# Rescheduling the Wq head sums and first self-attention projection around tile 1, across the SP, PE, DVE and Pool streams

A Trainium2 kernel in raw Bass, reviewed for correctness before it was run.

## The reference

~~~python
import numpy as np
import jax
import jax.numpy as jnp
def _softmax(x, axis=-1):
    return jax.nn.softmax(x, axis=axis)
def _gelu(x):
    return jax.nn.gelu(x, approximate=True)
def _silu(x):
    return jax.nn.silu(x)
def _sigmoid(x):
    return jax.nn.sigmoid(x)
def _layernorm(x, axis=-1, eps=1e-05):
    m = jnp.mean(x, axis=axis, keepdims=True)
    v = jnp.var(x, axis=axis, keepdims=True)
    return (x - m) / jnp.sqrt(v + eps)
def _scatter_add(tgt, idx, src, axis=0):
    return tgt.at[idx].add(src)
def _segment_sum(src, seg, n):
    return jax.ops.segment_sum(src, seg, n)
kernel_name = 'mk_perceiver_d1_seqx_r2_d7e19f'
def setup_inputs(seed: int=0):
    np.random.seed(seed)
    _w = jnp.asarray
    def _rec_inputs():
        import jax
        import jax.numpy as jnp
        _rk = jax.random.key(seed)
        x = -7.109e-05 + 0.9999 * jax.random.normal(jax.random.fold_in(_rk, 1), (64, 32, 2048), jnp.float32)
        _lenS = 32 - jax.random.randint(jax.random.fold_in(_rk, 7), (64,), 0, max(1, 32 // 4) + 1, jnp.int32)
        _lenS2 = 257 - jax.random.randint(jax.random.fold_in(_rk, 8), (64,), 0, max(1, 257 // 4) + 1, jnp.int32)
        _ctx_4096P = jax.random.normal(jax.random.fold_in(_rk, 11), (64, 16, 2048), jnp.float32)
        _ctx_4096c = jax.random.dirichlet(jax.random.fold_in(_rk, 511), 0.3 * jnp.ones((16,), jnp.float32), (64, 257))
        _ctx_4096t = jnp.einsum('bsk,bkd->bsd', _ctx_4096c, _ctx_4096P)
        _ctx_4096t = _ctx_4096t * jax.lax.rsqrt(jnp.mean(jnp.square(_ctx_4096t)) + 1e-12) * 0.953939
        ctx_4096 = -0.00010331 + 0.999899 * (_ctx_4096t + 0.3 * jax.random.normal(jax.random.fold_in(_rk, 611), (64, 257, 2048), jnp.float32))
        return (x, ctx_4096)
    x, ctx_4096 = _rec_inputs()
    def _L0_xattn_setup():
        import jax, jax.numpy as jnp
        import numpy as np
        key = jax.random.key(seed)
        k1, k2 = jax.random.split(key)
        B, Lq, Lk, D = (16, 512, 1024, 2048)
        query = jax.random.normal(k1, (B, Lq, D), dtype=jnp.float32)
        key_t = jax.random.normal(k2, (B, Lk, D), dtype=jnp.float32)
        return {'query': query, 'key': key_t}
    _L0_xattn_all = _L0_xattn_setup()
    _L0_xattn_in = {k: v for k, v in _L0_xattn_all.items() if k in ()}
    del _L0_xattn_all
    def _L0_attn_setup():
        import jax, jax.numpy as jnp
        import numpy as np
        EMB_DIM = 2048
        N_HEADS = 32
        QKV_DIM = EMB_DIM // N_HEADS
        B, S = (4, 2048)
        key = jax.random.key(seed)
        ks = jax.random.split(key, 7)
        std = 1.0 / np.sqrt(EMB_DIM)
        x = jax.random.normal(ks[0], (B, S, EMB_DIM), dtype=jnp.float32)
        Wq = jax.random.normal(ks[1], (EMB_DIM, QKV_DIM, N_HEADS), dtype=jnp.float32) * std
        bq = jnp.zeros((QKV_DIM, N_HEADS), dtype=jnp.float32)
        Wk = jax.random.normal(ks[2], (EMB_DIM, QKV_DIM, 1), dtype=jnp.float32) * std
        bk = jnp.zeros((QKV_DIM, 1), dtype=jnp.float32)
        Wv = jax.random.normal(ks[3], (EMB_DIM, QKV_DIM, 1), dtype=jnp.float32) * std
        bv = jnp.zeros((QKV_DIM, 1), dtype=jnp.float32)
        return {'x': x, 'Wq': Wq, 'bq': bq, 'Wk': Wk, 'bk': bk, 'Wv': Wv, 'bv': bv}
    _L0_attn_all = _L0_attn_setup()
    _L0_attn_in = {k: v for k, v in _L0_attn_all.items() if k in ('Wq', 'bq', 'Wk', 'bk', 'Wv', 'bv')}
    del _L0_attn_all
    def _L0_ffn_setup():
        import jax, jax.numpy as jnp
        import numpy as np
        OUT, IN, GROUP = (2048, 2048, 32)
        NGROUPS = OUT * IN // GROUP
        key = jax.random.key(seed)
        k1, k2, k3, k4 = jax.random.split(key, 4)
        x = jax.random.normal(k1, (4, 1024, IN), dtype=jnp.float32)
        weight_q3 = jax.random.randint(k2, (NGROUPS, GROUP), 0, 8, dtype=jnp.int32)
        ranges = jnp.sort(jax.random.normal(k3, (NGROUPS, 2), dtype=jnp.float32), axis=-1)
        weight_ranges = ranges.astype(jnp.float16)
        bias = jax.random.normal(k4, (OUT,), dtype=jnp.float16)
        return {'x': x, 'weight_q3': weight_q3, 'weight_ranges': weight_ranges, 'bias': bias}
    _L0_ffn_all = _L0_ffn_setup()
    _L0_ffn_in = {k: v for k, v in _L0_ffn_all.items() if k in ('weight_q3', 'weight_ranges', 'bias')}
    del _L0_ffn_all
    return {'x': x, 'ctx_4096': ctx_4096, 'L0_attn_Wq': _L0_attn_in['Wq'], 'L0_attn_bq': _L0_attn_in['bq'], 'L0_attn_Wk': _L0_attn_in['Wk'], 'L0_attn_bk': _L0_attn_in['bk'], 'L0_attn_Wv': _L0_attn_in['Wv'], 'L0_attn_bv': _L0_attn_in['bv'], 'L0_ffn_weight_q3': _L0_ffn_in['weight_q3'], 'L0_ffn_weight_ranges': _L0_ffn_in['weight_ranges'], 'L0_ffn_bias': _L0_ffn_in['bias']}
def reference(x, ctx_4096, L0_attn_Wq, L0_attn_bq, L0_attn_Wk, L0_attn_bk, L0_attn_Wv, L0_attn_bv, L0_ffn_weight_q3, L0_ffn_weight_ranges, L0_ffn_bias):
    import jax
    import jax.numpy as jnp
    def _L0_xattn_ref(query, key):
        import jax, jax.numpy as jnp
        import numpy as np
        a = jnp.einsum('bqd,bkd->bqk', query, key)
        e = jax.nn.softmax(a, axis=-1)
        c = jnp.einsum('bqk,bkd->bqd', e, key)
        return c
    def _L0_attn_ref(x, Wq, bq, Wk, bk, Wv, bv):
        import jax, jax.numpy as jnp
        import numpy as np
        EMB_DIM = 2048
        N_HEADS = 32
        QKV_DIM = EMB_DIM // N_HEADS
        B, S = (4, 2048)
        q = jnp.einsum('bsD,Ddh->bsdh', x, Wq) + bq
        k = (jnp.einsum('bsD,Ddh->bsdh', x, Wk) + bk)[..., 0]
        v = (jnp.einsum('bsD,Ddh->bsdh', x, Wv) + bv)[..., 0]
        qkv_dim = q.shape[-2]
        n_heads = q.shape[-1]
        scale = 1.0 / jnp.sqrt(jnp.asarray(qkv_dim, dtype=q.dtype))
        scores = jnp.einsum('bsdh,bse->bsde', q, k) * scale
        p = jax.nn.softmax(scores, axis=-1)
        o = jnp.einsum('bsde,bse->bsd', p, v)
        out = jnp.broadcast_to(o[..., None], o.shape + (n_heads,))
        return out.reshape(x.shape[:-1] + (qkv_dim * n_heads,))
    def _L0_ffn_ref(x, weight_q3, weight_ranges, bias):
        import jax, jax.numpy as jnp
        import numpy as np
        OUT, IN, GROUP = (2048, 2048, 32)
        NGROUPS = OUT * IN // GROUP
        r = weight_ranges.astype(jnp.float32)
        x_min = r[:, 0:1]
        x_max = r[:, 1:2]
        w = weight_q3.astype(jnp.float32) / 7.0 * (x_max - x_min) + x_min
        w = w.reshape(OUT, IN)
        out = jnp.einsum('bsi,oi->bso', x, w) + bias.astype(jnp.float32)
        return out
    x = x + _L0_xattn_ref(_layernorm(x, axis=-1), ctx_4096)
    x = x + _L0_attn_ref(_layernorm(x, axis=-1), L0_attn_Wq, L0_attn_bq, L0_attn_Wk, L0_attn_bk, L0_attn_Wv, L0_attn_bv)
    x = x + _L0_ffn_ref(_layernorm(x, axis=-1), L0_ffn_weight_q3, L0_ffn_weight_ranges, L0_ffn_bias)
    return x
_drawn_inputs = setup_inputs
def setup_inputs(seed=0):
    import zlib
    import numpy as np
    out = dict(_drawn_inputs(seed))
    spreads = {'L0_attn_bq': (0.0, 0.1), 'L0_attn_bk': (0.0, 0.1), 'L0_attn_bv': (0.0, 0.1)}
    factors = {}
    for name, (base, spread) in spreads.items():
        noise = np.random.default_rng([zlib.crc32(name.encode()), seed]).standard_normal(out[name].shape)
        drawn = base * np.exp(spread * noise) if base else spread * noise
        out[name] = jnp.asarray(drawn.astype(out[name].dtype))
    for name, factor in factors.items():
        out[name] = (out[name] * factor).astype(out[name].dtype)
    return out
~~~

## The kernel before

This version passed the check below.

Parts that the change does not touch are left out, as marked.

~~~python
from contextlib import ExitStack
import concourse.bass as bass
from concourse import mybir
F32 = mybir.dt.float32
F16 = mybir.dt.float16
BF16 = mybir.dt.bfloat16
I32 = mybir.dt.int32
NS = 4
LEVELS = 7.0
ALU = mybir.AluOpType
ACT = mybir.ActivationFunctionType
AX = mybir.AxisListType
P = 128
EPS = 1e-5
LO = 2048.0
class Shared:
    def __init__(self, xa, x2, last, row_slots, xb, w_low_last, prod, w_high_last, keysT, w_high_2, xn1T, step_of, least_of, rng,
                 qkv, top, den, num, rden, o, q_rows, ranges, rng_loaded, rows_loaded, range_step, ranges_ready,
                 scaled, w_ready):
        self.xa, self.x2 = xa, x2
        self.last, self.row_slots = last, row_slots
        self.xb, self.w_low_last = xb, w_low_last
# ... lines 23 to 30 left out
def wait(eng, sem, value):
    if isinstance(value, int) and value <= 0:
        return
    eng.wait_ge(sem, value)
def pass_by(eng, passed):
    eng.sem_inc(passed, 1)
def at(eng, value):
    return value if isinstance(value, int) else eng.snap(value)
def late(i, turns):
    return not isinstance(i, int) or i >= turns
def chain(eng, sem, base):
    state = [0]
# ... lines 43 to 47 left out
def build(nc, x, ctx_kv, Wq, bq, Wk, bk, Wv, bv, q3, ranges, bias, out):
    B, Q, D = x.shape
    K = ctx_kv.shape[1]
    DH, H = Wq.shape[1], Wq.shape[2]
    NB = P // Q
    NT = B // NB
    DC = D // P
    KC = K // P
    DB = D // 512
    CPB = 512 // P
    NW = 3 * DH
    GROUP = q3.shape[1]
    G = D // GROUP
    assert K == KC * P + 1 and D == DH * H and NT % 2 == 0
    x_tok = x.rearrange("b q d -> (b q) d")
    out_tok = out.rearrange("b q d -> (b q) d")
    x2_dram = nc.dram_tensor("x2_scratch", (B * Q, D), F32).ap()
    with ExitStack() as ctx:
        def sb(name, shape, dt):
            return ctx.enter_context(nc.sbuf_tensor(name, shape, dt))
        def sem(name):
            return ctx.enter_context(nc.semaphore(name))
# ... lines 70 to 72 left out
        OT = D // P
# ... lines 74 to 76 left out
        prod = sb("prod", [P, 2 * D], F32)
        xn1T = sb("xn1T", [P, DC, P], F32)
        keysT = sb("keysT", [P, 2 * D], F32)
        steps = xn1T[:].rearrange("p c n -> p (c n)")
        shared = Shared(
            xa=xa, x2=xa,
            last=last, row_slots=[last[:, n, :] for n in range(2)] + [keysT[:, n * D:(n + 1) * D] for n in range(2)],
            xb=xb, w_low_last=xb[:].rearrange("p a d -> p (a d)").bitcast(F16)
                               .rearrange("p (c n) -> p c n", n=512),
            prod=prod[:].rearrange("p (s q k) -> p s q k", s=NS, k=DH),
            w_high_last=prod[:].bitcast(F16).rearrange("p (c n) -> p c n", n=512),
            keysT=keysT[:], w_high_2=keysT[:].bitcast(F16).rearrange("p (c n) -> p c n", n=512),
# ... lines 89 to 106 left out
        attention(nc, ident, consts, consts_ready, x_tok, ctx_kv, Wq, bq, Wk, bk, Wv, bv, x2_dram, shared,
                  NT, NB, Q, D, DC, KC, DB, CPB, DH, H, NW, GROUP, G)
        feed_forward(nc, ident, consts, x2_dram, bias, out_tok, shared, NT, D, DC, DB, CPB, DH, H, GROUP, G)
EARLY_ROWS = 8
def row_slot(t):
# ... lines 112 to 130 left out
    link(nc.gpsimd.tensor_tensor(y, v, minus_half, ALU.pow))
    link(nc.gpsimd.tensor_tensor(a, y, y, ALU.mult))
    link(nc.gpsimd.tensor_tensor(a, a, v, ALU.mult))
    link(nc.gpsimd.tensor_tensor(a, a, minus_half, ALU.mult))
    link(nc.gpsimd.tensor_tensor(a, a, three_halves, ALU.add))
    link(nc.gpsimd.tensor_tensor(r, y, a, ALU.mult))
    link(nc.gpsimd.tensor_tensor(a, stats[:, 0:1], r, ALU.mult))
    return nc.gpsimd.tensor_tensor(nb, a, minus_one, ALU.mult)
NORM_LINKS = 8
NORM_CONSTS = (-0.5, EPS, 1.5, -1.0)
CONSTS_READY = 6
def attention(nc, ident, consts, consts_ready, x_tok, ctx_kv, Wq, bq, Wk, bk, Wv, bv, x2_dram, shared,
              NT, NB, Q, D, DC, KC, DB, CPB, DH, H, NW, GROUP, G):
    SCALE = float(DH) ** -0.5
    DS = DH // NS
    K0 = KC * P
    WRING = 3
    XN2_PAIR = 4
    PROJECT_AT = 8
    PV_ORDER = tuple(range(1, DB)) + (0,)
    EXP_AFTER = (1, 3, 5, 7)
    W_EARLY = 3
    with ExitStack() as ctx:
        def sb(name, shape, dt=F32):
            return ctx.enter_context(nc.sbuf_tensor(name, shape, dt))
        def psum(name, shape):
            return ctx.enter_context(nc.psum_tensor(name, shape, F32))
        def sem(name):
            return ctx.enter_context(nc.semaphore(name))
        xa, xb, xn1T, last, prod = shared.xa, shared.xb, shared.xn1T, shared.last, shared.prod
        qkv, top, den, num, rden, o = shared.qkv, shared.top, shared.den, shared.num, shared.rden, shared.o
        keys = sb("keys", [P, DB + 1, NB, KC, 512])
        xn = sb("xn", [P, D])
        xn2T = sb("xn2T", [P, DC, P])
        keysT = shared.keysT.rearrange("p (r b k) -> p r b k", b=NB, k=K0)
        wqkv = sb("wqkv", [P, DC, NW])
        bias_qkv = sb("bias_qkv", [P, NW])
        wstage = [xb[:, 1, :]] + [prod[:, 2 * h:2 * h + 2].rearrange("p s q k -> p (s q k)")
                                         for h in range(2)]
        junk = sb("junk", [P, D], BF16)
        probs = sb("probs", [P, K0])
        probsT = sb("probsT", [P, KC, P])
        bn1 = sb("bn1", [P, DB, 6])
# ... lines 174 to 188 left out
        keys_loaded = [sem(f"keys_loaded{n}") for n in range(DB + 1)]
        w_loaded = [sem(f"w_loaded{n}") for n in range(WRING)]
        small_loaded = sem("small_loaded")
        wkv_loaded = sem("wkv_loaded")
        w_summed = sem("w_summed")
        bank_full = [sem(f"bank_full{n}") for n in range(4)]
        bank_emptied = [sem(f"bank_emptied{n}") for n in range(4)]
# ... lines 196 to 233 left out
        def xn1_use(i):
            return 1 if isinstance(i, int) and i == 0 else i * 10
        def pair_use(i, j):
            if isinstance(i, int) and i == 0:
                return j + 2
            return i * 10 + (j + 1 if j < XN2_PAIR else j + 2)
        def xn2_use(i):
            return i * 10 + (XN2_PAIR + 1) if not isinstance(i, int) or i < NT else i * 10
        def tiles(eng, tile):
            tile(0, 0)
# ... lines 244 to 251 left out
        def slot(d, p):
            return DB if d == 0 and p == 1 else d
        def keys_landed(i, p, d):
            return landed(i, p) * NB if d == 0 else (i + 1) * (16 * NB)
        block = ctx.enter_context(nc.Block())
        @block.sync
        def _(sp):
# ... lines 259 to 283 left out
                    wait(sp, pv_filled, i * DB + (n + 1 - DB))
                    pass_by(sp, sp_passed)
                    load_block(i, p, d, batch)
            def store_x2(m, p):
                row0 = at(sp, m * P)
                wait(sp, x2_ready, m + 1)
                sp.dma_start(x2_dram[bass.ds(row0, P), :], xb[:, p, :]).then_inc(x2_stored[p], 16)
            load_x(0, 0)
            load_first(0, 0)
            load_others(0, 0)
            load_last(0, 0)
            load_x(1, 1)
            load_last(1, 1)
            load_first(1, 1)
            def tile(i, p):
                if late(i, 2):
                    store_x2(i - 2, p)
                if not isinstance(i, int) or i + 1 < NT:
                    load_others(i + 1, 1 - p)
                if not isinstance(i, int) or i + 2 < NT:
                    load_x(i + 2, p, freed=i + 1)
                    load_last(i + 2, p)
                    load_first(i + 2, p)
            tiles(sp, tile)
            sp.wait_ge(residual_ready, NT - 1)
            sp.dma_start(shared.rng, shared.ranges).then_inc(shared.rng_loaded, 16)
            sp.dma_start(last[:, 0, :].bitcast(I32), shared.q_rows[0]).then_inc(shared.rows_loaded[0], 16)
            sp.wait_ge(residual_ready, NT)
            sp.dma_start(last[:, 1, :].bitcast(I32), shared.q_rows[1]).then_inc(shared.rows_loaded[1], 16)
            sp.wait_ge(chunk_scored, NT * DC)
            for t in (2, 3):
                sp.dma_start(shared.row_slots[t].bitcast(I32), shared.q_rows[t]).then_inc(shared.rows_loaded[t], 16)
            for p in range(2):
                sp.wait_ge(x2_stored[p], 16 * (NT // 2 - 1))
        @block.tensor
        def _(pe):
            def turn(n, s, blocks):
                wait(pe, bank_emptied[s], n - 1)
                for j, block_in in enumerate(blocks):
                    mm = nc.tensor.transpose(bank[s][:, j * P:(j + 1) * P], block_in, ident[:])
                mm.then_inc(bank_full[s], 1)
            def turn_tokens(n, source):
                for u in range(4):
                    turn(n, u, [source[:, (4 * u + j) * P:(4 * u + j + 1) * P] for j in range(4)])
            def turn_chunk(i, p, c):
                block_slot = slot(c // CPB, p)
                if c % CPB == 0:
                    pe.wait_ge(keys_loaded[block_slot], keys_landed(i, p, c // CPB))
                for h in range(2):
                    turn(pair_use(i, c // 2), 2 * (c % 2) + h,
                         [keys[:, block_slot, 2 * h + b, kc, (c % CPB) * P:(c % CPB + 1) * P]
                          for b in range(2) for kc in range(KC)])
            def score_chunk(i, c):
                if c == 0:
                    wait(pe, probsT_read, i)
                if c % 4 == 0:
                    pe.wait_ge(bank_emptied[c // 4], xn1_use(i))
                for h in range(2):
                    pe.wait_ge(bank_emptied[2 * (c % 2) + h], pair_use(i, c // 2))
                for b in range(NB):
                    mm = nc.tensor.matmul(scores[b * Q:(b + 1) * Q, 0:K0], xn1T[:, c, b * Q:(b + 1) * Q],
                                          keysT[:, c % 4, b, :], start=(c == 0), stop=(c == DC - 1))
                mm.then_inc(chunk_scored, 1)
            def project(i):
                wait(pe, qkv_read, i - 1)
                for u in range(4):
                    pe.wait_ge(bank_emptied[u], xn2_use(i))
                for c in range(DC):
                    mm = nc.tensor.matmul(qkv_sums[:, 0:NW], xn2T[:, c, :], wqkv[:, c, :],
                                          start=(c == 0), stop=(c == DC - 1))
                mm.then_inc(qkv_done, 1)
            def turn_xn1(i):
                pe.wait_ge(xn1_ready, i + 1)
                turn_tokens(xn1_use(i), xn)
            def turn_ahead(i, p):
                turn_xn1(i)
                turn_chunk(i, p, 0)
                turn_chunk(i, p, 1)
            def tile(i, p):
                for c in range(DC):
                    if c + 2 < DC:
                        turn_chunk(i, p, c + 2)
                    if c + 2 == 2 * XN2_PAIR - 1 and late(i, 1):
                        pe.wait_ge(xn2_ready, i)
                        turn_tokens(xn2_use(i), xn)
                    if c == PROJECT_AT and late(i, 2):
                        project(i)
                    score_chunk(i, c)
                if isinstance(i, int) and i == 1:
                    pe.wait_ge(w_summed, DC)
                    pe.wait_ge(wkv_loaded, 32)
                    project(i)
                if not isinstance(i, int) or i + 1 < NT:
                    turn_ahead(i + 1, 1 - p)
                pe.wait_ge(probs_ready, (i + 1) * 2)
                for kc in range(KC):
                    mm = nc.tensor.transpose(scores[:, kc * P:(kc + 1) * P], probs[:, kc * P:(kc + 1) * P],
                                             ident[:])
                mm.then_inc(probsT_done, 1)
                pe.wait_ge(probsT_read, i + 1)
                for n, d in enumerate(PV_ORDER):
                    wait(pe, pv_emptied, i * DB + (n - 1))
                    for kc in range(KC):
                        for b in range(NB):
                            mm = nc.tensor.matmul(pvb[n % 2][b * Q:(b + 1) * Q, :],
                                                  probsT[:, kc, b * Q:(b + 1) * Q],
                                                  keys[:, slot(d, p), b, kc, :],
                                                  start=(kc == 0), stop=(kc == KC - 1))
                    mm.then_inc(pv_filled, 1)
            pe.wait_ge(consts_ready, CONSTS_READY)
            turn_ahead(0, 0)
            tiles(pe, tile)
            pe.wait_ge(xn2_ready, NT)
            turn_tokens(xn2_use(NT), xn)
            project(NT)
        @block.scalar
        def _(act):
            def empty(n, s, target):
                act.wait_ge(bank_full[s], n)
                nc.scalar.copy(target, bank[s][:]).then_inc(bank_emptied[s], 1)
            def empty_tokens(n, target):
                for u in range(4):
                    empty(n, u, target[:, 4 * u:4 * u + 4, :].rearrange("p c n -> p (c n)"))
            def exp_slice(m, s):
                act.wait_ge(prod_ready, m * NS + (s + 1))
                nc.scalar.activation(prod[:, s], prod[:, s], ACT.Exp, scale=SCALE).then_inc(exp_ready, 1)
            def empty_chunk(i, c):
                wait(act, chunk_scored, i * DC + (c - 3))
                for h in range(2):
                    empty(pair_use(i, c // 2), 2 * (c % 2) + h,
                          keysT[:, c % 4, 2 * h:2 * h + 2, :].rearrange("p b k -> p (b k)"))
            def tile(i, p):
                for c in range(DC):
                    if c >= 2:
                        empty_chunk(i, c)
                    if c == 2 * XN2_PAIR - 1 and late(i, 1):
                        empty_tokens(xn2_use(i), xn2T)
                    if c in EXP_AFTER and late(i, 2):
                        exp_slice(i - 2, EXP_AFTER.index(c))
                act.wait_ge(negmax_ready, i + 1)
# ... lines 424 to 426 left out
                nc.scalar.activation(row[:, 3:4], s_last[:, p:p + 1], ACT.Exp, bias=row[:, 1:2]).then_inc(probs_ready, 1)
                if not isinstance(i, int) or i + 1 < NT:
                    empty_tokens(xn1_use(i + 1), xn1T)
                act.wait_ge(probsT_done, i + 1)
                nc.scalar.copy(probsT[:].rearrange("p c n -> p (c n)"), scores[:, 0:K0]).then_inc(probsT_read, 1)
                if not isinstance(i, int) or i + 1 < NT:
                    empty_chunk(i + 1, 0)
                    empty_chunk(i + 1, 1)
# ... lines 435 to 437 left out
            tiles(act, tile)
            for s in range(NS):
                exp_slice(NT - 2, s)
            empty_tokens(xn2_use(NT), xn2T)
        @block.vector
        def _(dve):
# ... lines 444 to 451 left out
            def normalise(i, factors_ready, xn_ready, target, source, factors):
                dve.wait_ge(factors_ready, i + 1)
                nc.vector.tensor_scalar(target, source, factors[:, 3:4], factors[:, 4:5], ALU.mult,
                                        ALU.add).then_inc(xn_ready, 1)
            def qkv_out(i, p):
                q, k = qkv[:, p, 0:DH], qkv[:, p, DH:2 * DH]
                dve.wait_ge(qkv_done, i)
# ... lines 459 to 467 left out
            def sum_probs(m, s):
                dve.wait_ge(exp_ready, m * NS + (s + 1))
                nc.vector.tensor_reduce(den[:, s * DS:(s + 1) * DS], prod[:, s], AX.X,
                                        ALU.add).then_inc(den_ready, 1)
            def sum_weighted(m, s):
                dve.wait_ge(weighted_ready, m * NS + (s + 1))
                nc.vector.tensor_reduce(num[:, s * DS:(s + 1) * DS], prod[:, s], AX.X,
                                        ALU.add).then_inc(num_ready, 1)
            def finish_self(m):
                dve.wait_ge(den_ready, m * NS + NS)
                nc.vector.reciprocal(rden[:], den[:]).then_inc(rden_step, 1)
                dve.wait_ge(rden_step, m + 1)
                dve.wait_ge(num_ready, m * NS + NS)
                nc.vector.tensor_tensor(o[:], num[:], rden[:], ALU.mult).then_inc(o_ready, 1)
            def sum_heads(c):
                dve.wait_ge(w_loaded[c % WRING], 16 * (c // WRING + 1))
                nc.vector.tensor_reduce(wqkv[:, c, 0:DH],
                                        wstage[c % WRING].rearrange("p (d h) -> p d h", h=H),
                                        AX.X, ALU.add).then_inc(w_summed, 1)
            def score_last(i, p):
                dve.wait_ge(last_loaded[p], i * (8 * NB) + (16 - 8 * p) * NB)
# ... lines 489 to 492 left out
            def tile(i, p):
                link = chain(dve, softmax_step, i * 4)
                more = not isinstance(i, int) or i + 1 < NT
                if isinstance(i, int) and i == 1:
                    for c in range(W_EARLY):
                        sum_heads(c)
                if late(i, 2):
                    sum_probs(i - 2, 0)
                    sum_probs(i - 2, 1)
                    sum_weighted(i - 2, 0)
                    sum_probs(i - 2, 2)
                    sum_weighted(i - 2, 1)
                    sum_probs(i - 2, 3)
                    sum_weighted(i - 2, 2)
                    sum_weighted(i - 2, 3)
                    finish_self(i - 2)
                if more:
                    stats1(i + 1, 1 - p)
                if late(i, 2):
                    qkv_out(i, 1 - p)
                if more:
                    dve.wait_ge(bank_full[3], xn2_use(i) if late(i, 1) else xn1_use(i))
                    dve.wait_ge(last_scored, i + 1)
                    normalise(i + 1, factors1_ready, xn1_ready, xn[:], xa[:, 1 - p, :], nf1)
                    if late(i, 1):
                        score_last(i + 1, 1 - p)
                if isinstance(i, int) and i == 1:
                    for c in range(W_EARLY, DC):
                        sum_heads(c)
                dve.wait_ge(chunk_scored, (i + 1) * DC)
                wait(dve, probs_ready, i * 2)
                link(nc.vector.tensor_reduce(row[:, 0:1], scores[:, 0:K0], AX.X, ALU.max))
                dve.wait_ge(last_scored, i + 1)
                nc.vector.tensor_scalar(row[:, 1:2], row[:, 0:1], s_last[:, p:p + 1], -1.0, ALU.max,
                                        ALU.mult).then_inc(negmax_ready, 1)
                dve.wait_ge(probs_ready, (i + 1) * 2)
                link(nc.vector.tensor_tensor(row[:, 4:5], row[:, 2:3], row[:, 3:4], ALU.add))
                link(nc.vector.reciprocal(row[:, 5:6], row[:, 4:5]))
                link(nc.vector.tensor_tensor(row[:, 6:7], row[:, 3:4], row[:, 5:6], ALU.mult))
                if late(i, 2):
                    dve.wait_ge(x2_stored[p], landed(i - 2, p))
                nc.vector.scalar_tensor_tensor(xb[:, p, :], last[:, p, :], row[:, 6:7], xa[:, p, :], ALU.mult,
                                               ALU.add).then_inc(residual_ready, 1)
                if isinstance(i, int) and i == 1:
                    qkv_out(i, 0)
                dve.wait_ge(residual_ready, i + 1)
                wait(dve, factors2_ready, i)
                for n, d in enumerate(PV_ORDER):
                    part = xb[:, p, d * 512:(d + 1) * 512]
                    dve.wait_ge(pv_filled, i * DB + (n + 1))
                    nc.vector.scalar_tensor_tensor(part, pvb[n % 2][:], row[:, 5:6], part, ALU.mult,
                                                   ALU.add).then_inc(pv_emptied, 1)
                    dve.wait_ge(pv_emptied, i * DB + (n + 1))
                    nc.vector.bn_stats(bn2[:, d], part).then_inc(bn2_step, 1)
                dve.wait_ge(bn2_step, (i + 1) * DB)
                pass_by(dve, dve_passed)
                nc.vector.bn_aggr(mv2[:], bn2[:].rearrange("p d s -> p (d s)")).then_inc(stats2_ready, 1)
                if isinstance(i, int) and i == NT - 1:
                    dve.wait_ge(shared.rng_loaded, 16)
                    nc.vector.tensor_tensor(shared.step_of, shared.rng[:, :, :, 1], shared.rng[:, :, :, 0],
                                            ALU.subtract).then_inc(shared.range_step, 1)
                    nc.vector.tensor_scalar(shared.least_of, shared.rng[:, :, :, 0], LO, None,
                                            ALU.mult).then_inc(shared.ranges_ready, 1)
                    dve.wait_ge(shared.range_step, 1)
                    nc.vector.tensor_scalar(shared.step_of, shared.step_of, LO / LEVELS, None,
                                            ALU.mult).then_inc(shared.ranges_ready, 1)
                if more:
                    dve.wait_ge(bank_full[3], xn1_use(i + 1))
                if isinstance(i, int) and i == 0:
                    score_last(1, 1)
                dve.wait_ge(last_scored, i + 2 if more else NT)
                normalise(i, factors2_ready, xn2_ready, xn[:], xb[:, p, :], nf2)
            stats1(0, 0)
            normalise(0, factors1_ready, xn1_ready, xn[:], xa[:, 0, :], nf1)
            score_last(0, 0)
            dve.wait_ge(small_loaded, 48)
            nc.vector.tensor_reduce(bias_qkv[:, 0:DH], xb[:, 0, :].rearrange("p (d h) -> p d h", h=H), AX.X,
                                    ALU.add).then_inc(bias_step, 1)
            dve.wait_ge(bias_step, 1)
            tiles(dve, tile)
            dve.wait_ge(shared.ranges_ready, 2)
            scale_rows(nc, dve, shared, 0, GROUP, G)
            for s in range(NS):
                sum_probs(NT - 2, s)
            scale_rows(nc, dve, shared, 1, GROUP, G)
            qkv_out(NT, 1)
        @block.gpsimd
        def _(pool):
            def factors(i, step, mv, nf, stats_ready, factors_ready, xn_ready):
                link = chain(pool, step, i * NORM_LINKS)
                pool.wait_ge(stats_ready, i + 1)
                wait(pool, xn_ready, i)
                norm_factors(nc, pool, link, mv, nf, consts).then_inc(factors_ready, 1)
            def product(m, p, s):
                n = m * NS + (s + 1)
                S = prod[:, s]
                nc.gpsimd.tensor_tensor(S, qkv[:, p, s * DS:(s + 1) * DS].unsqueeze(2).broadcast_to((P, DS, DH)),
# ... lines 590 to 594 left out
            def weigh(m, p, s):
                pool.wait_ge(den_ready, m * NS + (s + 1))
                S = prod[:, s]
                nc.gpsimd.tensor_tensor(S, S, qkv[:, p, 2 * DH:3 * DH].unsqueeze(1).broadcast_to((P, DS, DH)),
                                        ALU.mult).then_inc(weighted_ready, 1)
            def products(m, p, slices):
                pool.wait_ge(top_ready, m + 1)
                for s in slices:
# ... lines 603 to 609 left out
            def tile(i, p):
                for s in range(NS):
                    weigh(i - 2, p, s)
                add_self(i - 2, p)
                if not isinstance(i, int) or i + 1 < NT:
                    factors(i + 1, norm1_step, mv1, nf1, stats1_ready, factors1_ready, xn1_ready)
                products(i - 1, 1 - p, range(NS))
                factors(i, norm2_step, mv2, nf2, stats2_ready, factors2_ready, xn2_ready)
            nc.gpsimd.memset(ident[:], 0.0).then_inc(consts_ready, 1)
# ... lines 619 to 624 left out
                           ).then_inc(small_loaded, 16)
            pool.dma_start(bias_qkv[:, DH:2 * DH], bk.rearrange("d o -> o d").broadcast_to((P, DH))
                           ).then_inc(small_loaded, 16)
            pool.dma_start(bias_qkv[:, 2 * DH:3 * DH], bv.rearrange("d o -> o d").broadcast_to((P, DH))
                           ).then_inc(small_loaded, 16)
            def load_w(c):
                wait(pool, w_summed, c - WRING + 1)
                pool.dma_start(wstage[c % WRING], Wq[c * P:(c + 1) * P].rearrange("p d h -> p (d h)")
                               ).then_inc(w_loaded[c % WRING], 16)
            factors(0, norm1_step, mv1, nf1, stats1_ready, factors1_ready, xn1_ready)
            factors(1, norm1_step, mv1, nf1, stats1_ready, factors1_ready, xn1_ready)
            pool.dma_start(wqkv[:, :, DH:2 * DH], Wk.rearrange("(c p) d o -> p c (d o)", p=P)
                           ).then_inc(wkv_loaded, 16)
            pool.dma_start(wqkv[:, :, 2 * DH:3 * DH], Wv.rearrange("(c p) d o -> p c (d o)", p=P)
                           ).then_inc(wkv_loaded, 16)
            for c in range(WRING):
                load_w(c)
            factors(0, norm2_step, mv2, nf2, stats2_ready, factors2_ready, xn2_ready)
            factors(2, norm1_step, mv1, nf1, stats1_ready, factors1_ready, xn1_ready)
            for c in range(WRING, DC):
                load_w(c)
            products(0, 0, (0, 1))
            factors(1, norm2_step, mv2, nf2, stats2_ready, factors2_ready, xn2_ready)
            products(0, 0, (2, 3))
            with pool.Fori(1, NT // 2 - 1) as j:
                tile(j * 2, 0)
                tile(j * 2 + 1, 1)
            tile(NT - 2, 0)
            tile(NT - 1, 1)
            add_least(nc, pool, shared, 0, GROUP, G)
            for s in range(NS):
                weigh(NT - 2, 0, s)
def feed_forward(nc, ident, consts, x2_dram, bias, out_tok, shared, NT, D, DC, DB, CPB, DH, H, GROUP, G):
    SCALE = float(DH) ** -0.5
    DS = DH // NS
    SELF_ADDS = (5, 11)
    SELF_PRODUCTS = (5, 6, 7, 8)
    SELF_EXPS = (5, 6, 7, 8)
    SELF_SUMS = {5: (0,), 6: (1,), 7: (2,), 8: (3,), 10: (4, 5), 11: (6, 7)}
    SELF_WEIGHS = {9: (0, 1), 10: (2, 3)}
    SELF_FINISH = 11
    SELF_STORES = (7, 12)
    OT = D // P
    with ExitStack() as ctx:
        def sb(name, shape, dt=F32):
            return ctx.enter_context(nc.sbuf_tensor(name, shape, dt))
        def sem(name):
            return ctx.enter_context(nc.semaphore(name))
        w_high = [sb(f"w_high{d}", [P, DC, 512], F16)[:] for d in range(2)] + [shared.w_high_2, shared.w_high_last]
        w_low = [sb(f"w_low{d}", [P, DC, 512], F16)[:] for d in range(DB - 1)] + [shared.w_low_last]
        bias_row = sb("bias_row", [P, D], F16)
        xn3 = sb("xn3", [P, D])
        row_slots = shared.row_slots
        def x2(i, p):
            return shared.x2[:, p, :] if isinstance(i, int) and i < 2 else shared.last[:, p, :]
        xb, qkv, top, prod = shared.xb, shared.qkv, shared.top, shared.prod
        den, num, rden, o = shared.den, shared.num, shared.rden, shared.o
        x_high = sb("x_high", [P, 2, DC, P], F16)
        x_low = sb("x_low", [P, 2, DC, P], F16)
        x_small = sb("x_small", [P, 2, DC, P], F16)
        bn3 = sb("bn3", [P, DB, 6])
        mv3 = sb("mv3", [P, 2])
        nf3 = sb("nf3", [P, 5])
        bank = [ctx.enter_context(nc.psum_tensor(f"turned{n}", [P, 512], F32)) for n in range(4)]
        y = [ctx.enter_context(nc.psum_tensor(f"y{n}", [P, 512], F32)) for n in range(DB)]
# ... lines 690 to 718 left out
        TPB = CPB
# ... lines 720 to 725 left out
        def more(i):
            return not isinstance(i, int) or i + 1 < NT
        def landed(i, p):
            return i * 8 + (16 - 8 * p)
# ... lines 730 to 738 left out
        def token_use(i):
            return TPB + 1 + i if isinstance(i, int) and i < 2 else i + (OT + 1)
        block = ctx.enter_context(nc.Block())
        @block.sync
        def _(sp):
            def load_x2(i, p, freed=None):
                row0 = at(sp, i * P)
                if freed is not None:
                    sp.wait_ge(*freed)
                sp.dma_start(x2(i, p), x2_dram[bass.ds(row0, P), :]).then_inc(x2_loaded[p], 16)
# ... lines 749 to 778 left out
        @block.tensor
        def _(pe):
            def turn(n, s, blocks):
                wait(pe, turned_emptied[s], n - 1)
                for j, block_in in enumerate(blocks):
                    mm = nc.tensor.transpose(bank[s][:, j * P:(j + 1) * P], block_in, ident[:])
                mm.then_inc(turned_full[s], 1)
            def turn_tokens(i):
                pe.wait_ge(xn3_ready, i + 1)
                for u in range(4):
                    turn(token_use(i), u, [xn3[:, (4 * u + j) * P:(4 * u + j + 1) * P] for j in range(4)])
            def turn_rows(t):
                pe.wait_ge(shared.w_ready, t + 1)
                for u in range(4):
                    turn(rows_use(t), u, [row_slots[row_slot(t)][:, (4 * u + j) * P:(4 * u + j + 1) * P] for j in range(4)])
            def product(p, d, bank_of, filled, halfway=()):
                wait(pe, y_emptied, filled - (DB - 1))
                for c in range(DC):
                    if c == DC // 2:
                        for t in halfway:
                            turn_rows(t)
# ... lines 800 to 803 left out
                    mm = nc.tensor.matmul(y[bank_of][:], x_small[:, p, c, :], w_low[d][:, c, :],
                                          start=False, stop=(c == DC - 1))
                mm.then_inc(y_filled, 1)
            for t in range(TPB):
                turn_rows(t)
            turn_tokens(0)
            for d in range(DB):
                for u in range(4):
                    pe.wait_ge(turned_emptied[u], rows_use(TPB * (d + 1) - 1))
                for p in range(2):
                    pe.wait_ge(small_ready, p + 1)
                    product(p, d, (2 * d + p) % DB, 2 * d + p, halfway=rows_beside(d, p)[0])
                    if p == 0 and d in (0, DB - 1):
# ... lines 817 to 819 left out
            def tile(i, p):
                pe.wait_ge(small_ready, i + 1)
                for d in range(DB):
                    if d == 2 and more(i):
# ... lines 824 to 827 left out
        def _(act):
# ... lines 829 to 833 left out
            def rows_high(t):
                if t == OT - TPB:
                    act.wait_ge(self_totals, NS)
                for u in range(4):
                    act.wait_ge(turned_full[u], rows_use(t))
# ... lines 839 to 857 left out
        def _(dve):
# ... lines 859 to 866 left out
            def normalise(i, p):
                dve.wait_ge(factors3_ready, i + 1)
                if late(i, 1):
                    dve.wait_ge(turned_full[3], token_use(i - 1) if isinstance(i, int) else i + OT)
                nc.vector.tensor_scalar(xn3[:], x2(i, p), nf3[:, 3:4], nf3[:, 4:5], ALU.mult,
                                        ALU.add).then_inc(xn3_ready, 1)
            def token_low(i, p):
                for u in range(4):
                    dve.wait_ge(high_ready, 4 * (token_use(i) - 1) + u + 1 if isinstance(i, int)
                                else i * 4 + (4 * OT + u + 1))
                    part = slice(4 * u, 4 * u + 4)
# ... lines 878 to 910 left out
            def finish_before():
                nc.vector.reciprocal(rden[:], den[:]).then_inc(before_rden, 1)
                dve.wait_ge(before_rden, 1)
                dve.wait_ge(before_totals, NS)
                nc.vector.tensor_tensor(o[:], num[:], rden[:], ALU.mult).then_inc(before_ready, 1)
            def finish_self():
                dve.wait_ge(before_ready, 1)
                dve.wait_ge(self_summed, NS)
                nc.vector.reciprocal(rden[:], den[:]).then_inc(self_rden, 1)
                dve.wait_ge(self_rden, 1)
                dve.wait_ge(self_totals, NS)
                dve.wait_ge(self_added, 1)
                nc.vector.tensor_tensor(o[:], num[:], rden[:], ALU.mult).then_inc(self_ready, 1)
# ... lines 924 to 969 left out
        def _(pool):
# ... lines 971 to 982 left out
            def product(s):
                S = prod[:, s]
# ... lines 985 to 990 left out
            def weigh(s):
                pool.wait_ge(self_summed, s + 1)
                S = prod[:, s]
# ... lines 994 to 1024 left out
_INS = ["x", "ctx_4096", "L0_attn_Wq", "L0_attn_bq", "L0_attn_Wk", "L0_attn_bk", "L0_attn_Wv", "L0_attn_bv",
        "L0_ffn_weight_q3", "L0_ffn_weight_ranges", "L0_ffn_bias"]
def kernel(**inputs):
# ... lines 1028 to 1032 left out
    for name in _INS:
        a = np.ascontiguousarray(inputs[name])
        arrays[name] = a
        args.append(nc.dram_tensor(name, a.shape, mybir.dt.from_np(a.dtype), kind="ExternalInput").ap())
    shape = arrays["x"].shape
    out = nc.dram_tensor("out", shape, F32, kind="ExternalOutput").ap()
# ... lines 1039 to 1041 left out
~~~

## The change

The start-up of the attention phase spends DVE time on reducing all sixteen Wq chunks before tile 1's softmax. The change splits that work: three chunks at the start of tile 1, three before its softmax, and ten after its PV accumulation and statistics. Tile 1's projection, `qkv_out(1, 0)`, the first two key-chunk turns of tile 2 and Pool's first products move later to match. SP also holds back tile 2's last-key and first-block loads until the final Wq loads may issue, so the weights get the DMA engines first.

~~~diff
--- before.py
+++ after.py
@@ -148,9 +148,9 @@
     XN2_PAIR = 4
     PROJECT_AT = 8
     PV_ORDER = tuple(range(1, DB)) + (0,)
     EXP_AFTER = (1, 3, 5, 7)
-    W_EARLY = 3
+    W_EARLY, W_HALF = 3, 6
     with ExitStack() as ctx:
         def sb(name, shape, dt=F32):
             return ctx.enter_context(nc.sbuf_tensor(name, shape, dt))
         def psum(name, shape):
@@ -301,8 +301,10 @@
                 if not isinstance(i, int) or i + 1 < NT:
                     load_others(i + 1, 1 - p)
                 if not isinstance(i, int) or i + 2 < NT:
                     load_x(i + 2, p, freed=i + 1)
+                    if isinstance(i, int) and i == 0:
+                        sp.wait_ge(w_summed, DC - WRING)
                     load_last(i + 2, p)
                     load_first(i + 2, p)
             tiles(sp, tile)
             sp.wait_ge(residual_ready, NT - 1)
@@ -368,13 +370,12 @@
                         turn_tokens(xn2_use(i), xn)
                     if c == PROJECT_AT and late(i, 2):
                         project(i)
                     score_chunk(i, c)
-                if isinstance(i, int) and i == 1:
-                    pe.wait_ge(w_summed, DC)
-                    pe.wait_ge(wkv_loaded, 32)
-                    project(i)
-                if not isinstance(i, int) or i + 1 < NT:
+                second = isinstance(i, int) and i == 1
+                if second:
+                    turn_xn1(2)
+                elif not isinstance(i, int) or i + 1 < NT:
                     turn_ahead(i + 1, 1 - p)
                 pe.wait_ge(probs_ready, (i + 1) * 2)
                 for kc in range(KC):
                     mm = nc.tensor.transpose(scores[:, kc * P:(kc + 1) * P], probs[:, kc * P:(kc + 1) * P],
@@ -389,8 +390,14 @@
                                                   probsT[:, kc, b * Q:(b + 1) * Q],
                                                   keys[:, slot(d, p), b, kc, :],
                                                   start=(kc == 0), stop=(kc == KC - 1))
                     mm.then_inc(pv_filled, 1)
+                if second:
+                    pe.wait_ge(w_summed, DC)
+                    pe.wait_ge(wkv_loaded, 32)
+                    project(1)
+                    turn_chunk(2, 0, 0)
+                    turn_chunk(2, 0, 1)
             pe.wait_ge(consts_ready, CONSTS_READY)
             turn_ahead(0, 0)
             tiles(pe, tile)
             pe.wait_ge(xn2_ready, NT)
@@ -516,9 +523,9 @@
                     normalise(i + 1, factors1_ready, xn1_ready, xn[:], xa[:, 1 - p, :], nf1)
                     if late(i, 1):
                         score_last(i + 1, 1 - p)
                 if isinstance(i, int) and i == 1:
-                    for c in range(W_EARLY, DC):
+                    for c in range(W_EARLY, W_HALF):
                         sum_heads(c)
                 dve.wait_ge(chunk_scored, (i + 1) * DC)
                 wait(dve, probs_ready, i * 2)
                 link(nc.vector.tensor_reduce(row[:, 0:1], scores[:, 0:K0], AX.X, ALU.max))
@@ -532,10 +539,8 @@
                 if late(i, 2):
                     dve.wait_ge(x2_stored[p], landed(i - 2, p))
                 nc.vector.scalar_tensor_tensor(xb[:, p, :], last[:, p, :], row[:, 6:7], xa[:, p, :], ALU.mult,
                                                ALU.add).then_inc(residual_ready, 1)
-                if isinstance(i, int) and i == 1:
-                    qkv_out(i, 0)
                 dve.wait_ge(residual_ready, i + 1)
                 wait(dve, factors2_ready, i)
                 for n, d in enumerate(PV_ORDER):
                     part = xb[:, p, d * 512:(d + 1) * 512]
@@ -546,8 +551,11 @@
                     nc.vector.bn_stats(bn2[:, d], part).then_inc(bn2_step, 1)
                 dve.wait_ge(bn2_step, (i + 1) * DB)
                 pass_by(dve, dve_passed)
                 nc.vector.bn_aggr(mv2[:], bn2[:].rearrange("p d s -> p (d s)")).then_inc(stats2_ready, 1)
+                if isinstance(i, int) and i == 1:
+                    for c in range(W_HALF, DC):
+                        sum_heads(c)
                 if isinstance(i, int) and i == NT - 1:
                     dve.wait_ge(shared.rng_loaded, 16)
                     nc.vector.tensor_tensor(shared.step_of, shared.rng[:, :, :, 1], shared.rng[:, :, :, 0],
                                             ALU.subtract).then_inc(shared.range_step, 1)
@@ -561,8 +569,10 @@
                 if isinstance(i, int) and i == 0:
                     score_last(1, 1)
                 dve.wait_ge(last_scored, i + 2 if more else NT)
                 normalise(i, factors2_ready, xn2_ready, xn[:], xb[:, p, :], nf2)
+                if isinstance(i, int) and i == 1:
+                    qkv_out(i, 0)
             stats1(0, 0)
             normalise(0, factors1_ready, xn1_ready, xn[:], xa[:, 0, :], nf1)
             score_last(0, 0)
             dve.wait_ge(small_loaded, 48)
@@ -642,11 +652,10 @@
             factors(0, norm2_step, mv2, nf2, stats2_ready, factors2_ready, xn2_ready)
             factors(2, norm1_step, mv1, nf1, stats1_ready, factors1_ready, xn1_ready)
             for c in range(WRING, DC):
                 load_w(c)
-            products(0, 0, (0, 1))
             factors(1, norm2_step, mv2, nf2, stats2_ready, factors2_ready, xn2_ready)
-            products(0, 0, (2, 3))
+            products(0, 0, range(NS))
             with pool.Fori(1, NT // 2 - 1) as j:
                 tile(j * 2, 0)
                 tile(j * 2 + 1, 1)
             tile(NT - 2, 0)
~~~

## The check

The check is the build for the chip, then a run in the instruction-level simulator with its race detector on. The run must end, and the outputs must be finite and agree with the reference within bounds. The ways it can end:

A. it passes
B. a data race: two accesses to the same memory (SBUF, PSUM or DRAM) that nothing orders, a PSUM bank conflict among them
C. a semaphore race: a wait that different increments can meet, or an increment or clear that is not ordered with a wait and can change what the wait sees
D. deadlock or hang: instructions wait on each other for ever, whether the build finds the cycle, the simulator stops, or the run times out
E. NaN or inf turns up in an output or on the way
F. wrong values: finite, but they differ from the reference by more than the check allows
G. a read of memory that was never written or still holds another tile's data, or an access out of bounds
H. the build refuses the kernel: no space, an operand or instruction that the hardware rules do not allow, or a check of the builder such as low-precision accumulation
I. the chip stops the program with an error

## The review, before the run

Numbers: NT=16, DC=16, DB=4, NB=4, WRING=3.

**New SP wait against DVE order (least trusted).** In SP's `tile(0, 0)`, `sp.wait_ge(w_summed, DC - WRING)` asks for 13 before `load_last(2, 0)` and `load_first(2, 0)`. Only `sum_heads` increments `w_summed`, by one per chunk. DVE runs `tile(1, 1)` in this order:
- `sum_heads` for c=0..2, so `w_summed` = 3.
- `stats1(2, 0)`. Its x comes from `load_x(2, 0, freed=1)`, issued before the new wait, so it can run.
- The wait on `bank_full[3]` for `xn2_use(1)` = 15, the wait for `last_scored` 2, then `normalise(2, ...)`. PE's turns for these use tile 1 keys, which were already requested.
- `if late(i, 1): score_last(i + 1, 1 - p)`, which is `score_last(2, 0)`. `late(1, 1)` is true.

`score_last(2, 0)` waits for `last_loaded[0]` at 2·32 + 16·4 = 128. `load_last(0, 0)` accounts for the first 64, by the wait of `score_last(0, 0)`. The other 64 come from `load_last(2, 0)`, which sits behind the SP wait.

The sums c=3..5 follow `score_last(2, 0)` in DVE's program, and c=6..15 follow `bn_aggr`. So SP waits for 13 with `w_summed` at 3, while DVE waits for a load SP has not issued. DVE is one in-order stream, so nothing can pass. Pool cannot break the cycle: `load_w(3..5)` issue at counts 1..3, and `load_w(6)` needs 4. PE finishes scoring tile 1 and `turn_xn1(2)`, then stops at `probs_ready` 4. ACT stops at `negmax_ready` 2. The old code had no such SP wait, so `last_loaded[0]` reached 128 independently of the sums.

**xb[:, 1, :] as a staging slot.** This is a second fault, hidden behind the first. `wstage[0]` is `xb[:, 1, :]`, used for c = 0, 3, 6, 9, 12, 15. Tile 1's residual also writes it: `scalar_tensor_tensor(xb[:, p, :], ...)` with p=1. Previously all sixteen sums preceded that write. Now `load_w(6)` issues once `w_summed` is 4, and nothing orders its DMA write with the residual. Loads 9, 12 and 15 would then overwrite tile 1's accumulated residual before normalisation and `store_x2(1, 1)`. Removing the SP wait alone would expose a data race and wrong values. In this run `load_w(6)` is never issued and the residual of tile 1 is never reached.

**prod halves as staging.** `products(0, 0, range(NS))` waits for `top_ready`, set through `qkv_out(1, 0)`, which follows all sums and the projection. Safe.

**Pool order.** `factors(1, norm2)` must now precede products, because `normalise(1, factors2_ready, ...)` precedes `qkv_out(1, 0)` on DVE. The move does that. `load_w(15)` needs 13, and the late sums do not wait for `factors(1, norm2)`. No second cycle here.

**PE order.** `turn_xn1(2)` takes use 20 after `pair_use(1, 7)` = 19. The moved `turn_chunk(2, 0, 0)` and `(2, 0, 1)` keep their bank use numbers. `project(1)` waits for `w_summed` 16 and `wkv_loaded` 32 after PV, when DVE's late sums need nothing further from PE. Safe in isolation.

**ACT.** It drains tile 2's xn1 banks, copies probsT, then waits for the chunk turns. This matches PE's new order.

**Semaphore increments.** `w_summed` rises on one in-order engine, so its threshold is unambiguous. Shapes, dtypes, PSUM tensors and arithmetic are unchanged.

The first failure should be the hang in tile 1. The staging race stays unreached unless it is reported without running that far.

Chances: A 1%, B 5%, C 1%, D 90%, E 0%, F 2%, G 1%, H 0%, I 0%.

Forecast: D.

## The result

The version deadlocked.

~~~text
DeadlockException: Deadlock detected!
simulate(): machine quiescent with 9 timeline(s) still parked — deadlock:
  core 0 I-108: parked on SemWait { wait: SyncWait { sync_type: semaphore, id: 124, ant_name: Some("w_summed"), wait_mode: sem_ge_imm, wait_value: Some(13), wait_reg: None }, receive_overhead_ns: 0 }
  core 0 I-1150: parked on DeviceAcquire { device: Engine { engine: PE, component: WAIT_STAGE }, role: OTHER, parts: DeviceParts { mask: 65535, mode: 0 } }
  core 0 I-1150: parked on SemWait { wait: SyncWait { sync_type: semaphore, id: 148, ant_name: Some("probs_ready"), wait_mode: sem_ge_imm, wait_value: Some(4), wait_reg: None }, receive_overhead_ns: 29 }
  core 0 I-1151: parked on DeviceAcquire { device: Engine { engine: PE, component: WAIT_STAGE }, role: OTHER, parts: DeviceParts { mask: 65535, mode: 0 } }
  core 0 I-1153: parked on DeviceAcquire { device: Engine { engine: PE, component: WAIT_STAGE }, role: OTHER, parts: DeviceParts { mask: 65535, mode: 0 } }
  core 0 I-2991: parked on SemWait { wait: SyncWait { sync_type: semaphore, id: 147, ant_name: Some("negmax_ready"), wait_mode: sem_ge_imm, wait_value: Some(2), wait_reg: None }, receive_overhead_ns: 4 }
  core 0 I-3688: parked on SemWait { wait: SyncWait { sync_type: semaphore, id: 112, ant_name: Some("last_loaded0"), wait_mode: sem_ge_imm, wait_value: Some(128), wait_reg: None }, receive_overhead_ns: 11 }
  core 0 I-4325: parked on SemWait { wait: SyncWait { sync_type: semaphore, id: 124, ant_name: Some("w_summed"), wait_mode: sem_ge_imm, wait_value: Some(4), wait_reg: None }, receive_overhead_ns: 8 }
  Core 0: DVE waits for SP, SP waits for DVE.
  The program has branches, so an instruction said to be still to come may never run.
  Core 0: DVE is stuck at I-3688 (EventSemaphore, just before kernel.py:497): last_loaded0 (Sem112) is 64 and must be >= 128. SP I-109 (DMACopy, kernel.py:267) would add 16, but comes 1 instruction after I-108, where SP is stuck; 7 more instructions would add to it.
  Core 0: SP is stuck at I-108 (EventSemaphore, just before kernel.py:267): w_summed (Sem124) is 3 and must be >= 13. DVE I-3691 (TensorReduce, kernel.py:491) would add 1, but comes 3 instructions after I-3688, where DVE is stuck; 12 more instructions would add to it.
  Core 0: PL is stuck at I-4325 (DMACopy, kernel.py:642): w_summed (Sem124) is 3 and must be >= 4. DVE I-3691 (TensorReduce, kernel.py:491) would add 1, but comes 3 instructions after I-3688, where DVE is stuck; 12 more instructions would add to it.
[cut]
~~~

## The repair

A later version passed the same check. Against the failing version:

~~~diff
--- before.py
+++ after.py
@@ -138,41 +138,41 @@
     return nc.gpsimd.tensor_tensor(nb, a, minus_one, ALU.mult)
 NORM_LINKS = 8
 NORM_CONSTS = (-0.5, EPS, 1.5, -1.0)
 CONSTS_READY = 6
 def attention(nc, ident, consts, consts_ready, x_tok, ctx_kv, Wq, bq, Wk, bk, Wv, bv, x2_dram, shared,
               NT, NB, Q, D, DC, KC, DB, CPB, DH, H, NW, GROUP, G):
     SCALE = float(DH) ** -0.5
     DS = DH // NS
     K0 = KC * P
-    WRING = 3
+    WRING = 4
     XN2_PAIR = 4
     PROJECT_AT = 8
     PV_ORDER = tuple(range(1, DB)) + (0,)
     EXP_AFTER = (1, 3, 5, 7)
-    W_EARLY, W_HALF = 3, 6
+    W_EARLY, W_HALF = 4, 8
     with ExitStack() as ctx:
         def sb(name, shape, dt=F32):
             return ctx.enter_context(nc.sbuf_tensor(name, shape, dt))
         def psum(name, shape):
             return ctx.enter_context(nc.psum_tensor(name, shape, F32))
         def sem(name):
             return ctx.enter_context(nc.semaphore(name))
         xa, xb, xn1T, last, prod = shared.xa, shared.xb, shared.xn1T, shared.last, shared.prod
         qkv, top, den, num, rden, o = shared.qkv, shared.top, shared.den, shared.num, shared.rden, shared.o
         keys = sb("keys", [P, DB + 1, NB, KC, 512])
         xn = sb("xn", [P, D])
         xn2T = sb("xn2T", [P, DC, P])
         keysT = shared.keysT.rearrange("p (r b k) -> p r b k", b=NB, k=K0)
         wqkv = sb("wqkv", [P, DC, NW])
         bias_qkv = sb("bias_qkv", [P, NW])
-        wstage = [xb[:, 1, :]] + [prod[:, 2 * h:2 * h + 2].rearrange("p s q k -> p (s q k)")
-                                         for h in range(2)]
+        wstage = ([prod[:, 2 * h:2 * h + 2].rearrange("p s q k -> p (s q k)") for h in range(2)]
+                  + [keys[:, 0, 2 * h:2 * h + 2].rearrange("p b c n -> p (b c n)") for h in range(2)])
         junk = sb("junk", [P, D], BF16)
         probs = sb("probs", [P, K0])
         probsT = sb("probsT", [P, KC, P])
         bn1 = sb("bn1", [P, DB, 6])
         bn2 = sb("bn2", [P, DB, 6])
         mv1 = sb("mv1", [P, 2])
         mv2 = sb("mv2", [P, 2])
         nf1 = sb("nf1", [P, 5])
         nf2 = sb("nf2", [P, 5])
@@ -296,21 +296,21 @@
             load_last(1, 1)
             load_first(1, 1)
             def tile(i, p):
                 if late(i, 2):
                     store_x2(i - 2, p)
                 if not isinstance(i, int) or i + 1 < NT:
                     load_others(i + 1, 1 - p)
                 if not isinstance(i, int) or i + 2 < NT:
                     load_x(i + 2, p, freed=i + 1)
+                    load_last(i + 2, p)
                     if isinstance(i, int) and i == 0:
-                        sp.wait_ge(w_summed, DC - WRING)
-                    load_last(i + 2, p)
+                        sp.wait_ge(w_summed, DC)
                     load_first(i + 2, p)
             tiles(sp, tile)
             sp.wait_ge(residual_ready, NT - 1)
             sp.dma_start(shared.rng, shared.ranges).then_inc(shared.rng_loaded, 16)
             sp.dma_start(last[:, 0, :].bitcast(I32), shared.q_rows[0]).then_inc(shared.rows_loaded[0], 16)
             sp.wait_ge(residual_ready, NT)
             sp.dma_start(last[:, 1, :].bitcast(I32), shared.q_rows[1]).then_inc(shared.rows_loaded[1], 16)
             sp.wait_ge(chunk_scored, NT * DC)
             for t in (2, 3):
@@ -633,31 +633,35 @@
                                     pattern=[[-1, P]], channel_multiplier=1).then_inc(consts_ready, 1)
             pool.dma_start(xb[:, 0, :], bq.rearrange("d h -> (d h)").unsqueeze(0).broadcast_to((P, DH * H))
                            ).then_inc(small_loaded, 16)
             pool.dma_start(bias_qkv[:, DH:2 * DH], bk.rearrange("d o -> o d").broadcast_to((P, DH))
                            ).then_inc(small_loaded, 16)
             pool.dma_start(bias_qkv[:, 2 * DH:3 * DH], bv.rearrange("d o -> o d").broadcast_to((P, DH))
                            ).then_inc(small_loaded, 16)
             def load_w(c):
                 wait(pool, w_summed, c - WRING + 1)
+                if c == 2:
+                    pool.wait_ge(pv_filled, DB)
                 pool.dma_start(wstage[c % WRING], Wq[c * P:(c + 1) * P].rearrange("p d h -> p (d h)")
                                ).then_inc(w_loaded[c % WRING], 16)
             factors(0, norm1_step, mv1, nf1, stats1_ready, factors1_ready, xn1_ready)
             factors(1, norm1_step, mv1, nf1, stats1_ready, factors1_ready, xn1_ready)
             pool.dma_start(wqkv[:, :, DH:2 * DH], Wk.rearrange("(c p) d o -> p c (d o)", p=P)
                            ).then_inc(wkv_loaded, 16)
             pool.dma_start(wqkv[:, :, 2 * DH:3 * DH], Wv.rearrange("(c p) d o -> p c (d o)", p=P)
                            ).then_inc(wkv_loaded, 16)
-            for c in range(WRING):
+            for c in range(2):
                 load_w(c)
             factors(0, norm2_step, mv2, nf2, stats2_ready, factors2_ready, xn2_ready)
+            for c in range(2, W_HALF):
+                load_w(c)
             factors(2, norm1_step, mv1, nf1, stats1_ready, factors1_ready, xn1_ready)
-            for c in range(WRING, DC):
+            for c in range(W_HALF, DC):
                 load_w(c)
             factors(1, norm2_step, mv2, nf2, stats2_ready, factors2_ready, xn2_ready)
             products(0, 0, range(NS))
             with pool.Fori(1, NT // 2 - 1) as j:
                 tile(j * 2, 0)
                 tile(j * 2 + 1, 1)
             tile(NT - 2, 0)
             tile(NT - 1, 1)
             add_least(nc, pool, shared, 0, GROUP, G)
~~~

## Which parts matter

Each of these was run through the same check:

- the repair without its part at lines 152 to 152 (from `W_EARLY, W_HALF = 3, 6`) of the failing version: passed the check
- the repair without its part at lines 642 to 642 (from `pool.dma_start(wstage[c % WRING], Wq[c * P:(c + 1) * P].rearrange("p d`) of the failing version: passed the check
- the repair without its part at lines 650 to 654 (from `for c in range(WRING):`) of the failing version: passed the check
- only the part of the repair at lines 147 to 147 (from `WRING = 3`) of the failing version: was refused by the build ("IndexError: list index out of range /   line 582, in _: tiles(dve, tile) /   line 244, in tiles: tile(1, 1)")
- only the part of the repair at lines 168 to 169 (from `wstage = [xb[:, 1, :]] + [prod[:, 2 * h:2 * h + 2].rearrange("p s q k `) of the failing version: failed with a data race ("RaceCondition: Single-core race (core 0) / WRITE(keys) without proper synchronization with prior op READ(keys) which is PE instruction #17, but this WRITE is only synchronized with PE instructions through #0. The current op is SDMA packets on SWDGE queue 0 (qPoolDynamic) engines 0,1,2,3,4,5,6,7,8,9,10,11,12,13,14,15 (#7 on engine 0). / Prior Instruction I-521 :  PE Matmult wait:S[bank_emptied0]>=1 out=[dt.float32@bank0_set:[[512, 128], [1, 128]]] in=[dt.float32@ident_set:[[128, 128], [1, 128]], dt.float32@keys_set:[[20480, 128], [1, 128]]] start_tensor_c")
- only the part of the repair at lines 305 to 307 (from `if isinstance(i, int) and i == 0:`) of the failing version: failed with a data race ("RaceCondition: Single-core race (core 0) / WRITE(xb) without proper synchronization with prior op WRITE(xb) that updates w_loaded0 to 48, but this WRITE only waited on w_loaded0 >= 32. The prior op is SDMA packets on SWDGE queue 0 (qPoolDynamic) engines 0,1,2,3,4,5,6,7,8,9,10,11,12,13,14,15 (#11 on engine 0). / Prior Instruction I-4325 :  PL DMACopy wait:S[w_summed]>=4 out=[dt.float32@xb_set+2048:[[4096, 128], [1, 2048]]] in=[dt.float32@L0_attn_Wq_set+1572864:[[2048, 128], [1, 2048]]] queue=qPoolDynamic mode=Copy oob_is_err=True cce_op=AluOpType.bypass s")

## Why

Two engines each wait for work that lies behind the other's wait.

**Code order on SP.** In `tile(0, 0)`, SP issues `load_others(1, 1)` and `load_x(2, 0, freed=1)`. It then reaches the added `sp.wait_ge(w_summed, DC - WRING)`, which is 16 − 3 = 13. Only after that come `load_last(2, 0)` and `load_first(2, 0)`.

**Code order on DVE.** In `tile(1, 1)`:
- The `W_EARLY` loop sums c = 0, 1, 2, so `w_summed` is 3.
- `stats1(2, 0)` and `normalise(2, ...)` follow.
- `score_last(2, 0)` comes next. Its wait is `last_loaded[0]` at 2·32 + 16·4 = 128.
- The sums for c = 3..5 come after it.
- The sums for c = 6..15 come after `bn_aggr`.

The thirteenth sum is c = 12, in the last group. DVE needs `load_last(2, 0)`, which stands behind SP's wait. SP needs sums that stand behind DVE's wait.

The message gives the same numbers. `last_loaded0` is 64 and must reach 128, and SP I-109 would add to it one instruction after I-108. `w_summed` is 3 and must reach 13, and the next reduce is three instructions past DVE's stop. One reduce plus "12 more" is thirteen, exactly c = 3..15.

The other parked streams follow from this. Pool waits for 4, which is the wait of `load_w(6)`. ACT waits for `negmax_ready` 2, and PE for `probs_ready` 4.

**What removes the deadlock.** The repair puts `load_last(i + 2, p)` ahead of the wait. The load DVE needs no longer depends on any sum. This cures the cycle. With only that part, the run ended in a data race instead, and the race names I-4325, the Pool DMA at Wq offset 1572864 = 6·128·2048, which is `load_w(6)`. That DMA needs `w_summed` ≥ 4, so DVE had passed `score_last(2, 0)`.

**The second fault.** `wstage[0]` was `xb[:, 1, :]`. The race is a write of `xb` that waited only for `w_loaded0` ≥ 32, reached by `sum_heads(3)`, against `load_w(6)`, which raises it to 48. The writer is not printed. Tile 1's residual into `xb[:, 1, :]`, which follows `sum_heads(3)` on DVE, fits.

The new `wstage` leaves `xb`, keeps the two halves of `prod` and adds the two halves of `keys[:, 0]`. That is why the SP wait becomes `DC` and stands before `load_first`: for even tiles the first block lands in that slot, so every sum that reads it, c = 15 the last of them, must have finished.

**Ordering the new slot.** With only the new `wstage`, the check reported a write of `keys` racing a PE read. SWDGE DMA #7, counted from 0, is `load_w(2)`, after three bias loads, two K/V weight loads and `load_w(0)`, `load_w(1)`. The repair orders this load in two ways: `pool.wait_ge(pv_filled, DB)`, and the move of loads 2 and up behind `factors(0, norm2_step, ...)`. The latter waits for `stats2_ready` 1, which DVE raises after tile 0's PV. Each was left out singly and the check passed, so either one was enough for the check. Leaving out both was not run.

**Not needed.** `W_EARLY, W_HALF = 4, 8` could stay at 3, 6, and the check passed. `WRING = 4` alone fails at build, because `wstage` then has three entries.

**Not settled.** The repair without `WRING = 4` was not run. The reorder of `load_last` and the new threshold `DC` form one part, so they were not tested separately.

## On a chip

It would hang on a chip too. Each engine runs its own instruction stream and synchronises with the others only through semaphores, and neither SP nor DVE passes a wait to reach a later instruction; and the Trainium skill's "Debugging Trainium Hangs" lists an unsatisfiable set of semaphore waits as a cause of hangs. This rests on that page and the code; no chip run is shown.

## The review in hindsight

The forecast was right, and for the right reason. The deciding step was to list DVE's `tile(1, 1)` in program order and set `score_last(2, 0)` between the third and fourth sums, with 3 against 13 on `w_summed` and 64 against 128 on `last_loaded[0]`. Those are the values the tool printed, and Pool's stop at count 4 was named as well.

The review also predicted the second fault: that `load_w(6)` into `xb[:, 1, :]` has nothing ordering it with tile 1's residual, and that taking away the cycle would expose it. The run with only the SP part of the repair reported a race on `xb` with that very DMA. The review's further claim of "wrong values" is not shown by any run.

## What to carry to other kernels

When a new wait goes in front of a load, list the program order of the engine that raises the semaphore and find whether anything before the awaited increment needs, directly or through another engine, that load or anything else behind the new wait. Compare the number of increments reachable before that consumer with the threshold; here it was 3 against 13.

When work is moved later, also check its staging buffers: a slot that was idle in the old order may be rewritten in the new one. A first failure can hide a second, as the race on `xb` came out only once the cycle was gone.
